# Deeper software pipeline for the pooling tail: block-sum matmul and final reduction each one slot later, with the Pool engine's buffer waits split

A Trainium2 kernel in raw Bass, reviewed for correctness before it was run.

## The reference

~~~python
import numpy as np
import jax
import jax.numpy as jnp
def _softmax(x, axis=-1):
    return jax.nn.softmax(x, axis=axis)
def _gelu(x):
    return jax.nn.gelu(x, approximate=True)
def _silu(x):
    return jax.nn.silu(x)
def _sigmoid(x):
    return jax.nn.sigmoid(x)
def _layernorm(x, axis=-1, eps=1e-05):
    m = jnp.mean(x, axis=axis, keepdims=True)
    v = jnp.var(x, axis=axis, keepdims=True)
    return (x - m) / jnp.sqrt(v + eps)
def _scatter_add(tgt, idx, src, axis=0):
    return tgt.at[idx].add(src)
def _segment_sum(src, seg, n):
    return jax.ops.segment_sum(src, seg, n)
kernel_name = 'mk_rec_standalone_d1_rec_r8_39ba68'
def setup_inputs(seed: int=0):
    np.random.seed(seed)
    _w = jnp.asarray
    def _rec_inputs():
        import jax
        import jax.numpy as jnp
        _rk = jax.random.key(seed)
        r_user_emb = -0.000608245 + 0.100131 * jax.random.normal(jax.random.fold_in(_rk, 1), (2048, 16), jnp.float32)
        r_seq1_emb = -1.33793e-05 + 0.0999936 * jax.random.normal(jax.random.fold_in(_rk, 2), (2048, 200, 16), jnp.float32)
        r_target1_emb = -0.00064186 + 0.0999588 * jax.random.normal(jax.random.fold_in(_rk, 3), (2048, 16), jnp.float32)
        r_seq2_emb = 9.72762e-06 + 0.100021 * jax.random.normal(jax.random.fold_in(_rk, 4), (2048, 200, 16), jnp.float32)
        r_target2_emb = 0.000458123 + 0.100259 * jax.random.normal(jax.random.fold_in(_rk, 5), (2048, 16), jnp.float32)
        r_seq1_len = jax.random.randint(jax.random.fold_in(_rk, 6), (2048,), 1, 201, jnp.int32)
        r_seq2_len = jax.random.randint(jax.random.fold_in(_rk, 7), (2048,), 1, 201, jnp.int32)
        return (r_user_emb, r_seq1_emb, r_target1_emb, r_seq2_emb, r_target2_emb, r_seq1_len, r_seq2_len)
    r_user_emb, r_seq1_emb, r_target1_emb, r_seq2_emb, r_target2_emb, r_seq1_len, r_seq2_len = _rec_inputs()
    def _L0_rec_setup():
        import jax, jax.numpy as jnp
        import numpy as np
        B, L, D = (512, 200, 16)
        AH1, AH2 = (16, 8)
        MH1, MH2 = (32, 16)
        def dice(x, alpha):
            p = jax.nn.sigmoid(x)
            return p * x + (1.0 - p) * alpha * x
        def din_attention(target, seq, length, p):
            t = jnp.broadcast_to(target[:, None, :], seq.shape)
            inp = jnp.concatenate([t, seq, t - seq, t * seq], axis=-1)
            h = dice(inp @ p['aW1'] + p['ab1'], p['aal1'])
            h = dice(h @ p['aW2'] + p['ab2'], p['aal2'])
            score = (h @ p['aW3'] + p['ab3'])[..., 0]
            mask = jnp.arange(L, dtype=jnp.int32)[None, :] < length[:, None]
            score = jnp.where(mask, score, 0.0)
            return jnp.einsum('bl,bld->bd', score, seq)
        def mlp(x, p):
            h = dice(x @ p['mW1'] + p['mb1'], p['mal1'])
            h = dice(h @ p['mW2'] + p['mb2'], p['mal2'])
            return jax.nn.sigmoid(h @ p['mW3'] + p['mb3'])
        key = jax.random.key(seed)
        ks = jax.random.split(key, 24)
        s = 0.01 ** 0.5
        d = {'user_emb': jax.random.normal(ks[0], (B, D)) * s, 'seq1_emb': jax.random.normal(ks[1], (B, L, D)) * s, 'target1_emb': jax.random.normal(ks[2], (B, D)) * s, 'seq2_emb': jax.random.normal(ks[3], (B, L, D)) * s, 'target2_emb': jax.random.normal(ks[4], (B, D)) * s, 'seq1_len': jax.random.randint(ks[5], (B,), 1, L + 1, dtype=jnp.int32), 'seq2_len': jax.random.randint(ks[6], (B,), 1, L + 1, dtype=jnp.int32), 'aW1': jax.random.normal(ks[7], (4 * D, AH1)) * 0.1, 'ab1': jnp.zeros((AH1,)), 'aal1': jnp.zeros((AH1,)), 'aW2': jax.random.normal(ks[8], (AH1, AH2)) * 0.1, 'ab2': jnp.zeros((AH2,)), 'aal2': jnp.zeros((AH2,)), 'aW3': jax.random.normal(ks[9], (AH2, 1)) * 0.1, 'ab3': jnp.zeros((1,)), 'mW1': jax.random.normal(ks[10], (5 * D, MH1)) * 0.1, 'mb1': jnp.zeros((MH1,)), 'mal1': jnp.zeros((MH1,)), 'mW2': jax.random.normal(ks[11], (MH1, MH2)) * 0.1, 'mb2': jnp.zeros((MH2,)), 'mal2': jnp.zeros((MH2,)), 'mW3': jax.random.normal(ks[12], (MH2, 1)) * 0.1, 'mb3': jnp.zeros((1,))}
        return d
    _L0_rec_all = _L0_rec_setup()
    _L0_rec_in = {k: v for k, v in _L0_rec_all.items() if k in ('aW1', 'ab1', 'aal1', 'aW2', 'ab2', 'aal2', 'aW3', 'ab3', 'mW1', 'mb1', 'mal1', 'mW2', 'mb2', 'mal2', 'mW3', 'mb3')}
    del _L0_rec_all
    return {'r_user_emb': r_user_emb, 'r_seq1_emb': r_seq1_emb, 'r_target1_emb': r_target1_emb, 'r_seq2_emb': r_seq2_emb, 'r_target2_emb': r_target2_emb, 'r_seq1_len': r_seq1_len, 'r_seq2_len': r_seq2_len, 'L0_rec_aW1': _L0_rec_in['aW1'], 'L0_rec_ab1': _L0_rec_in['ab1'], 'L0_rec_aal1': _L0_rec_in['aal1'], 'L0_rec_aW2': _L0_rec_in['aW2'], 'L0_rec_ab2': _L0_rec_in['ab2'], 'L0_rec_aal2': _L0_rec_in['aal2'], 'L0_rec_aW3': _L0_rec_in['aW3'], 'L0_rec_ab3': _L0_rec_in['ab3'], 'L0_rec_mW1': _L0_rec_in['mW1'], 'L0_rec_mb1': _L0_rec_in['mb1'], 'L0_rec_mal1': _L0_rec_in['mal1'], 'L0_rec_mW2': _L0_rec_in['mW2'], 'L0_rec_mb2': _L0_rec_in['mb2'], 'L0_rec_mal2': _L0_rec_in['mal2'], 'L0_rec_mW3': _L0_rec_in['mW3'], 'L0_rec_mb3': _L0_rec_in['mb3']}
def reference(r_user_emb, r_seq1_emb, r_target1_emb, r_seq2_emb, r_target2_emb, r_seq1_len, r_seq2_len, L0_rec_aW1, L0_rec_ab1, L0_rec_aal1, L0_rec_aW2, L0_rec_ab2, L0_rec_aal2, L0_rec_aW3, L0_rec_ab3, L0_rec_mW1, L0_rec_mb1, L0_rec_mal1, L0_rec_mW2, L0_rec_mb2, L0_rec_mal2, L0_rec_mW3, L0_rec_mb3):
    import jax
    import jax.numpy as jnp
    def _L0_rec_ref(user_emb, seq1_emb, target1_emb, seq2_emb, target2_emb, seq1_len, seq2_len, aW1, ab1, aal1, aW2, ab2, aal2, aW3, ab3, mW1, mb1, mal1, mW2, mb2, mal2, mW3, mb3):
        import jax, jax.numpy as jnp
        import numpy as np
        B, L, D = (512, 200, 16)
        AH1, AH2 = (16, 8)
        MH1, MH2 = (32, 16)
        def dice(x, alpha):
            p = jax.nn.sigmoid(x)
            return p * x + (1.0 - p) * alpha * x
        def din_attention(target, seq, length, p):
            t = jnp.broadcast_to(target[:, None, :], seq.shape)
            inp = jnp.concatenate([t, seq, t - seq, t * seq], axis=-1)
            h = dice(inp @ p['aW1'] + p['ab1'], p['aal1'])
            h = dice(h @ p['aW2'] + p['ab2'], p['aal2'])
            score = (h @ p['aW3'] + p['ab3'])[..., 0]
            mask = jnp.arange(L, dtype=jnp.int32)[None, :] < length[:, None]
            score = jnp.where(mask, score, 0.0)
            return jnp.einsum('bl,bld->bd', score, seq)
        def mlp(x, p):
            h = dice(x @ p['mW1'] + p['mb1'], p['mal1'])
            h = dice(h @ p['mW2'] + p['mb2'], p['mal2'])
            return jax.nn.sigmoid(h @ p['mW3'] + p['mb3'])
        p = dict(aW1=aW1, ab1=ab1, aal1=aal1, aW2=aW2, ab2=ab2, aal2=aal2, aW3=aW3, ab3=ab3, mW1=mW1, mb1=mb1, mal1=mal1, mW2=mW2, mb2=mb2, mal2=mal2, mW3=mW3, mb3=mb3)
        pool1 = din_attention(target1_emb, seq1_emb, seq1_len, p)
        pool2 = din_attention(target2_emb, seq2_emb, seq2_len, p)
        emb = jnp.concatenate([user_emb, pool1, target1_emb, pool2, target2_emb], axis=1)
        return mlp(emb, p)
    y = _L0_rec_ref(r_user_emb, r_seq1_emb, r_target1_emb, r_seq2_emb, r_target2_emb, r_seq1_len, r_seq2_len, L0_rec_aW1, L0_rec_ab1, L0_rec_aal1, L0_rec_aW2, L0_rec_ab2, L0_rec_aal2, L0_rec_aW3, L0_rec_ab3, L0_rec_mW1, L0_rec_mb1, L0_rec_mal1, L0_rec_mW2, L0_rec_mb2, L0_rec_mal2, L0_rec_mW3, L0_rec_mb3)
    return y
_drawn_inputs = setup_inputs
def setup_inputs(seed=0):
    import zlib
    import numpy as np
    out = dict(_drawn_inputs(seed))
    spreads = {'L0_rec_ab1': (0.0, 0.8),
     'L0_rec_aal1': (0.0, 0.8),
     'L0_rec_ab2': (0.0, 0.8),
     'L0_rec_aal2': (0.0, 0.8),
     'L0_rec_mb1': (0.0, 0.8),
     'L0_rec_mal1': (0.0, 0.8),
     'L0_rec_mb2': (0.0, 0.8),
     'L0_rec_mal2': (0.0, 0.8)}
    factors = {'r_user_emb': 8.0,
     'r_seq1_emb': 8.0,
     'r_target1_emb': 8.0,
     'r_seq2_emb': 8.0,
     'r_target2_emb': 8.0,
     'L0_rec_aW1': 8.0,
     'L0_rec_aW2': 8.0,
     'L0_rec_aW3': 8.0,
     'L0_rec_mW1': 8.0,
     'L0_rec_mW2': 8.0,
     'L0_rec_mW3': 8.0}
    for name, (base, spread) in spreads.items():
        noise = np.random.default_rng([zlib.crc32(name.encode()), seed]).standard_normal(out[name].shape)
        drawn = base * np.exp(spread * noise) if base else spread * noise
        out[name] = jnp.asarray(drawn.astype(out[name].dtype))
    for name, factor in factors.items():
        out[name] = (out[name] * factor).astype(out[name].dtype)
    return out
~~~

## The kernel before

This version passed the check below.

~~~python
from contextlib import ExitStack
import numpy as np
import concourse.bass as bass
from concourse import mybir
F32 = mybir.dt.float32
BF16 = mybir.dt.bfloat16
I32 = mybir.dt.int32
U16 = mybir.dt.uint16
ALU = mybir.AluOpType
ACT = mybir.ActivationFunctionType
AX_X = mybir.AxisListType.X
P = 128
B, L, D = 2048, 200, 16
AH1, AH2 = 16, 8
MH1, MH2 = 32, 16
TU = 64
NT = 2 * B // TU
NU, NI = 8, 4
NK = L // NI
KH = NK // 2
KC = 5
UC = NK * NI
COLS = NU * UC
HC = COLS // 2
BC = 2 * UC
SC = NU * KC * NI
RING = 6
PARTS = 3
CK = PARTS * NU
FC = (KH + 1) * D // 2
C_G8 = 0
C_POOL = C_G8 + 8
C_TOK = C_POOL + 32
C_Q4 = C_TOK + NK
C_JT = C_Q4 + 4
C_W3 = C_JT + 4
C_END = C_W3 + KC * P
K_R1, K_R8, K_R16, K_R32, K_SEL = 0, P, 2 * P, 3 * P, 4 * P
K_ONE8 = K_SEL + 4 * P
K_W32 = K_ONE8 + P
K_W16A = K_W32 + MH2 + 2
K_W8 = K_W16A + 2
K_W16B = K_W8 + 3
K_MW1 = K_W16B + 4 * AH1 + AH2 + 2
K_B1 = K_MW1 + MH1
K_B3 = K_B1 + AH1
K_END = K_B3 + 2
R_MW2, R_MB1 = 0, MH2
R_AL = R_MB1 + 1
R_B2, R_W3 = R_AL + 4, R_AL + 5
R_W1 = R_W3 + 1
R_W2 = R_W1 + 4 * AH1
R_W3M, R_MB2 = R_W2 + AH2, R_W2 + AH2 + 1
R_M1 = R_MB2 + 1
R_B3, R_MB3 = R_M1 + 4 * MH1, R_M1 + 4 * MH1 + 1
R_END = R_MB3 + 1
A_M1, A_1, A_M2, A_2 = range(4)
def shape_constants():
    p = np.arange(P)
    big = np.zeros((P, C_END), np.float32)
    big[:, C_G8:C_G8 + 8] = p[:, None] // 16 == np.arange(8)
    big[:, C_POOL:C_POOL + 32] = p[:, None] // 4 == np.arange(32)
    big[:, C_TOK:C_TOK + NK] = NK * (p[:, None] % 4) + np.arange(NK)
    big[:, C_Q4:C_Q4 + 4] = p[:, None] // 32 == np.arange(4)
    big[:, C_JT:C_JT + 4] = 2 * (p[:, None] // 64) + (p[:, None] // 16) % 2 == np.arange(4)
    w3 = np.zeros((P, KC, P), np.float32)
    for r in range(P):
        half, q, j = r // 64, (r // 16) % 4, (r // 8) % 2
        for kk in range(KC):
            w3[r, kk, 32 * q + 2 * (KC * half + kk) + j] = 1
    big[:, C_W3:] = w3.reshape(P, -1)
    rep = np.zeros((5 * D, K_W32), np.float32)
    rep[:8, K_ONE8:] = 1
    for at, width in ((K_R1, 1), (K_R8, 8), (K_R16, 16), (K_R32, 32)):
        rep[:width, at:at + P] = np.arange(width)[:, None] == p % width
    for p_ in range(P):
        kh, f = (p_ // 32) % 2, p_ % 16
        rep[(2 * D if kh else 0) + f, K_SEL + p_] = 1
        if kh == 0:
            rep[4 * D + f, K_SEL + P + p_] = 1
        rep[D + f, K_SEL + 2 * P + p_] = 1
        rep[3 * D + f, K_SEL + 3 * P + p_] = 1
    hot = np.zeros((CK, 4, BC), np.float32)
    for k in range(CK):
        u = k % NU
        hot[k, u // 2, (u % 2) * UC:(u % 2 + 1) * UC] = 1
    hot_bits = hot.reshape(CK, -1).astype(np.uint16) * np.uint16(0x3F80)
    return big, rep, hot_bits
def build(nc, seqs, targets, lens, heads, params, cbig, chot, y_out):
    bias_dram = nc.dram_tensor("bias_parts", (NT, CK * P), BF16).ap()
    with ExitStack() as ctx:
        def sb(name, shape, dt=F32):
            return ctx.enter_context(nc.sbuf_tensor(name, shape, dt))
        def psum(name, shape):
            return ctx.enter_context(nc.psum_tensor(name, shape, F32))
        def sem(name):
            return ctx.enter_context(nc.semaphore(name))
        big = sb("big", [P, C_END])
        par = sb("par", [5 * D, K_END])
        hot = sb("hot", [CK, 4 * BC], BF16)
        ones = sb("ones", [1, NT])
        R = sb("R", [P, R_END])
        beta = sb("beta", [P, 4])
        is_one = sb("is_one", [P, 4])
        ratio = sb("ratio", [P, 4])
        inv_beta = sb("inv_beta", [P, 4])
        oma = sb("oma", [P, 4])
        w3beta = sb("w3beta", [P, 1])
        w2beta = sb("w2beta", [P, AH2])
        w3ab = sb("w3ab", [8, 2])
        Ws = sb("Ws", [P, AH1])
        Wc = sb("Wc", [P, AH1])
        BDc = sb("BDc", [P, P])
        BD2 = sb("BD2", [P, 64])
        W3s = sb("W3s", [P, KC * P])
        M1 = sb("M1", [P, 4, P])
        M2 = sb("M2", [P, 64])
        M3 = sb("M3", [64, 4])
        tnat = sb("tnat", [P, 512])
        tT = sb("tT", [P, NT * NU])
        lens_i = sb("lens_i", [P, P], I32)
        LN = sb("LN", [P, P])
        Cres = sb("Cres", [NT, NU * P])
        C3 = sb("C3", [NT, PARTS, NU * P], BF16)
        Z = sb("Z", [P, 2, 512])
        ZT = sb("ZT", [P, 2, 512])
        pooled = sb("pooled", [P, NT * D])
        pooledT = sb("pooledT", [P, NT * D])
        X = sb("X", [P, RING, 2 * NK * D])
        cb = sb("cb", [CK, RING, P], BF16)
        XT = sb("XT", [P, 2, COLS])
        W1t = sb("W1t", [P, 2, P])
        W1c = sb("W1c", [P, 2, P])
        W1 = sb("W1", [P, 2, NU, P])
        G1 = sb("G1", [P, 2, 2, BC])
        H1 = sb("H1", [P, 2, COLS])
        G2 = sb("G2", [P, 2, 2, BC])
        H2 = sb("H2", [P, 2, HC])
        SCb = sb("SCb", [P, 2, SC])
        SR = sb("SR", [P, 2, SC])
        MK = sb("MK", [P, 2, 2 * NK], I32)
        SM = sb("SM", [P, 2, 2 * NK])
        PR = sb("PR", [P, 2, 2 * NK * D])
        PF = sb("PF", [P, 2, 2, (KH + 1) * D])
        g1 = sb("g1", [P, 512])
        h1 = sb("h1", [P, 512])
        g2 = sb("g2", [64, 512])
        h2 = sb("h2", [64, 512])
        yt = sb("yt", [4, 512])
        x1 = psum("x1", [P, 4, 512])
        x2 = psum("x2", [P, 2, 512])
        sc = psum("sc", [P, 512])
        pp = psum("pp", [P, 512])
        params_in, targets_in, heads_in, big_in, hot_in, lens_in = (
            sem(n) for n in ("params_in", "targets_in", "heads_in", "big_in", "hot_in", "lens_in"))
        x_in = [sem(f"x_in{r}") for r in range(RING)]
        cb_in = [sem(f"cb_in{r}") for r in range(RING)]
        zeroed, rep_done, rep_ready, par_ready = sem("zeroed"), sem("rep_done"), sem("rep_ready"), sem("par_ready")
        dve_chain = sem("dve_chain")
        tT_ready, bdc_ready, c_done, c_split, c_stored = sem("tT_ready"), sem("bdc_ready"), sem("c_done"), sem("c_split"), sem("c_stored")
        w23_ready, m_ready = sem("w23_ready"), sem("m_ready")
        xt_ready, w_ready, l1_done, silu1_ready, h1_ready = sem("xt_ready"), sem("w_ready"), sem("l1_done"), sem("silu1_ready"), sem("h1_ready")
        l2_done, silu2_ready, h2_ready = sem("l2_done"), sem("silu2_ready"), sem("h2_ready")
        l3_done, s_evac, st_done, ws_ready, mk_done, sm_ready = sem("l3_done"), sem("s_evac"), sem("st_done"), sem("ws_ready"), sem("mk_done"), sem("sm_ready")
        prod_ready, sum_done, pooled_done = sem("prod_ready"), sem("sum_done"), sem("pooled_done")
        w_mul, w_add = sem("w_mul"), sem("w_add")
        fold_ready, w3ab_ready = sem("fold_ready"), sem("w3ab_ready")
        zt_ready, pt_ready, head_mm, head_sig, head_gate, head_h, y_ready, y_stored = (
            sem(n) for n in ("zt_ready", "pt_ready", "head_mm", "head_sig", "head_gate", "head_h", "y_ready", "y_stored"))
        tok = big[:, C_TOK:C_TOK + NK]
        FIRST, LAST = -2, NT + 4
        LOOP0 = 5
        LOOPS = (NT - 1 - LOOP0) // RING
        LOOP1 = LOOP0 + LOOPS * RING
        def run_slots(eng, step):
            for s in range(FIRST, LOOP0):
                step(s, s)
            with eng.Fori(0, LOOPS) as n:
                for d in range(RING):
                    step(n * RING + (LOOP0 + d), LOOP0 + d, n)
            for s in range(LOOP1, LAST):
                step(s, s)
        def tile(slot, known, rnd, lag):
            return rnd is not None or 0 <= known - lag < NT, slot - lag, known - lag
        def tiles_before(t, known, rnd, n):
            return rnd is not None or known >= n
        def loads(known, rnd):
            done = 16 * (known // RING + 1)
            return done if rnd is None else rnd * 16 + done
        block = ctx.enter_context(nc.Block())
        @block.sync
        def _(sp):
            def load_x(t, r):
                sp.dma_start(X[:, r, :].rearrange("p (j c) -> p j c", j=2),
                             seqs[bass.ds(t, 1), :, :, :].rearrange("o j p c -> p (o j) c")).then_inc(x_in[r], 16)
            def load_bias(t, r):
                sp.dma_start(cb[:, r, :], bias_dram[bass.ds(t, 1), :].rearrange("o (k m) -> (o k) m", m=P)
                             ).then_inc(cb_in[r], 16)
            sp.dma_start(tnat[:], targets).then_inc(targets_in, 16)
            for t in range(RING):
                load_x(t, t)
            sp.wait_ge(c_split, PARTS)
            sp.dma_start(bias_dram[:, :], C3[:].rearrange("t a m -> t (a m)")).then_inc(c_stored, 16)
            sp.wait_ge(c_stored, 16)
            for t in range(RING):
                load_bias(t, t)
            sp.dma_start(Z[:].rearrange("p n c -> p (n c)"), heads).then_inc(heads_in, 16)
            def load(t, r):
                sp.wait_ge(prod_ready, t - (RING - 1))
                load_x(t, r)
                load_bias(t, r)
            rounds = (NT - RING) // RING
            with sp.Fori(0, rounds) as n:
                for r in range(RING):
                    load(n * RING + (RING + r), r)
            for t in range(RING * (rounds + 1), NT):
                load(t, t % RING)
            sp.wait_ge(y_ready, 1)
            sp.dma_start(y_out, yt[:]).then_inc(y_stored, 16)
            sp.wait_ge(y_stored, 16)
        @block.scalar
        def _(act):
            act.dma_start(par[:], params).then_inc(params_in, 16)
            act.dma_start(big[:], cbig).then_inc(big_in, 16)
            act.dma_start(hot[:].bitcast(U16), chot).then_inc(hot_in, 16)
            act.dma_start(lens_i[:], lens).then_inc(lens_in, 16)
            act.wait_ge(big_in, 16)
            act.wait_ge(rep_ready, 1)
            def step(slot, known, rnd=None):
                runs, t, k = tile(slot, known, rnd, 3)
                if runs:
                    act.wait_ge(l3_done, t + 1)
                    if tiles_before(t, k, rnd, 2):
                        act.wait_ge(st_done, t - 1)
                    nc.scalar.activation(SCb[:, k % 2, :].rearrange("p (k u i) -> p k u i", u=NU, i=NI),
                                         sc[:, 0:SC].rearrange("p (u k i) -> p k u i", u=NU, i=NI),
                                         ACT.Identity, bias=R[:, R_B3:R_B3 + 1]).then_inc(s_evac, 1)
                runs, t, k = tile(slot, known, rnd, 0)
                for a in range(2):
                    runs, t, k = tile(slot, known, rnd, 0)
                    if runs:
                        act.wait_ge(l1_done, 2 * t + (a + 1))
                        nc.scalar.activation(G1[:, a], x1[:, 2 * a:2 * a + 2, 0:BC], ACT.Silu).then_inc(silu1_ready, 1)
                    runs, t, k = tile(slot, known, rnd, -1)
                    if runs:
                        if a == 0:
                            act.wait_ge(w_add, t + 1)
                            if tiles_before(t, k, rnd, 2):
                                act.wait_ge(l1_done, 2 * t - 2)
                        for g in range(4 * a, 4 * a + 4):
                            nc.scalar.activation(
                                W1[:, k % 2, :, g * AH1:(g + 1) * AH1],
                                W1c[:, k % 2, :].rearrange("p (u h) -> p u h", u=NU),
                                ACT.Identity, scale=big[:, C_G8 + g:C_G8 + g + 1]).then_inc(w_ready, 1)
                runs, t, k = tile(slot, known, rnd, 1)
                if runs:
                    act.wait_ge(l2_done, t + 1)
                    if tiles_before(t, k, rnd, 2):
                        act.wait_ge(h2_ready, t - 1)
                    nc.scalar.activation(G2[:, k % 2], x2[:, :, 0:BC], ACT.Silu,
                                         bias=R[:, R_B2:R_B2 + 1]).then_inc(silu2_ready, 1)
            run_slots(act, step)
            act.wait_ge(head_mm, 1)
            nc.scalar.activation(g1[:], x1[:, 0, :], ACT.Sigmoid, bias=R[:, R_MB1:R_MB1 + 1]).then_inc(head_sig, 1)
            act.wait_ge(head_mm, 2)
            nc.scalar.activation(g2[:], x1[0:64, 1, :], ACT.Sigmoid, bias=R[0:64, R_MB2:R_MB2 + 1]).then_inc(head_sig, 1)
            act.wait_ge(head_mm, 3)
            nc.scalar.activation(yt[:], x1[0:4, 2, :], ACT.Sigmoid, bias=R[0:4, R_MB3:R_MB3 + 1]).then_inc(y_ready, 1)
        @block.vector
        def _(dve):
            count = [0]
            def chain(ins):
                count[0] += 1
                ins.then_inc(dve_chain, 1)
                dve.wait_ge(dve_chain, count[0])
            nc.vector.memset(ones[:], 1.0).then_inc(zeroed, 1)
            nc.vector.memset(PF[:], 0.0).then_inc(zeroed, 1)
            dve.wait_ge(targets_in, 16)
            nc.vector.transpose(tT[:], tnat[:]).then_inc(tT_ready, 1)
            w8 = par[0:8, K_W8:K_W8 + 3]
            dve.wait_ge(params_in, 16)
            chain(nc.vector.tensor_tensor(w3ab[:, 0:1], w8[:, 2:3], w8[:, 0:1], ALU.mult))
            nc.vector.tensor_tensor(w3ab[:, 1:2], w3ab[:, 0:1], w8[:, 1:2], ALU.mult).then_inc(w3ab_ready, 1)
            dve.wait_ge(rep_done, 1)
            nc.vector.tensor_copy(R[:], x2[:, 0, 0:R_END]).then_inc(rep_ready, 1)
            dve.wait_ge(rep_ready, 1)
            dve.wait_ge(big_in, 16)
            w1m = [R[:, R_W1 + m * AH1:R_W1 + (m + 1) * AH1] for m in range(4)]
            nc.vector.tensor_tensor(Ws[:], w1m[1], w1m[2], ALU.subtract).then_inc(ws_ready, 1)
            chain(nc.vector.tensor_tensor(Wc[:], w1m[0], w1m[2], ALU.add))
            nc.vector.tensor_tensor(BDc[:].rearrange("p (g h) -> p g h", g=8),
                                    big[:, C_G8:C_G8 + 8].unsqueeze(2).to_broadcast([P, 8, AH1]),
                                    Wc[:].unsqueeze(1).to_broadcast([P, 8, AH1]), ALU.mult).then_inc(bdc_ready, 1)
            alphas = R[:, R_AL:R_AL + 4]
            chain(nc.vector.tensor_scalar(oma[:], alphas, -1.0, 1.0, ALU.mult, ALU.add))
            chain(nc.vector.tensor_scalar(is_one[:], oma[:], 0.0, 2.0 ** -30, ALU.is_equal, ALU.mult))
            chain(nc.vector.tensor_tensor(beta[:], oma[:], is_one[:], ALU.add))
            chain(nc.vector.reciprocal(inv_beta[:], beta[:]))
            chain(nc.vector.tensor_tensor(ratio[:], alphas, inv_beta[:], ALU.mult))
            chain(nc.vector.tensor_scalar(w2beta[:], R[:, R_W2:R_W2 + AH2], beta[:, A_1:A_1 + 1], None, ALU.mult))
            nc.vector.tensor_tensor(BD2[:].rearrange("p (g h) -> p g h", g=8),
                                    big[:, C_G8:C_G8 + 8].unsqueeze(2).to_broadcast([P, 8, AH2]),
                                    w2beta[:].unsqueeze(1).to_broadcast([P, 8, AH2]),
                                    ALU.mult).then_inc(par_ready, 1)
            dve.wait_ge(c_done, 1)
            c_ps = x1[0:NT, 0:2, :].rearrange("p b c -> p (b c)")
            nc.vector.tensor_copy(C3[:, 0, :], c_ps).then_inc(c_split, 1)
            dve.wait_ge(c_split, 1)
            chain(nc.vector.tensor_tensor(Cres[:], c_ps, C3[:, 0, :], ALU.subtract))
            nc.vector.tensor_copy(C3[:, 1, :], Cres[:]).then_inc(c_split, 1)
            dve.wait_ge(c_split, 2)
            chain(nc.vector.tensor_tensor(Cres[:], Cres[:], C3[:, 1, :], ALU.subtract))
            nc.vector.tensor_copy(C3[:, 2, :], Cres[:]).then_inc(c_split, 1)
            dve.wait_ge(lens_in, 16)
            chain(nc.vector.tensor_copy(LN[:], lens_i[:]))
            chain(nc.vector.tensor_scalar(w3beta[:], R[:, R_W3:R_W3 + 1], beta[:, A_2:A_2 + 1], None, ALU.mult))
            nc.vector.tensor_scalar(W3s[:], big[:, C_W3:C_END], w3beta[:, 0:1], None,
                                    ALU.mult).then_inc(par_ready, 1)
            def step(slot, known, rnd=None):
                runs, t, k = tile(slot, known, rnd, -1)
                if runs:
                    dve.wait_ge(x_in[k % RING], loads(k, rnd))
                    if tiles_before(t, k, rnd, 2):
                        dve.wait_ge(l1_done, 2 * t - 2)
                    nc.vector.transpose(
                        XT[:, k % 2, :].rearrange("p (u k i) -> p k u i", u=NU, i=NI),
                        X[:, k % RING, :].rearrange("p (j k f) -> p k j f", j=2, f=D)).then_inc(xt_ready, 1)
                runs, t, k = tile(slot, known, rnd, 3)
                if runs:
                    dve.wait_ge(s_evac, t + 1)
                    if tiles_before(t, k, rnd, 2):
                        dve.wait_ge(sm_ready, t - 1)
                    nc.vector.transpose(SR[:, k % 2, :], SCb[:, k % 2, :]).then_inc(st_done, 1)
                    for j in range(2):
                        nc.vector.tensor_scalar(MK[:, k % 2, j * NK:(j + 1) * NK], tok, LN[:, bass.ds(t * 2 + j, 1)],
                                                -1.0, ALU.is_lt, ALU.mult).then_inc(mk_done, 1)
                    dve.wait_ge(st_done, t + 1)
                    dve.wait_ge(mk_done, 2 * t + 2)
                    nc.vector.tensor_tensor(
                        SM[:, k % 2, :].bitcast(I32).rearrange("p (j m k) -> p j m k", j=2, k=KC),
                        MK[:, k % 2, :].rearrange("p (j m k) -> p j m k", j=2, k=KC),
                        SR[:, k % 2, :].bitcast(I32).rearrange("p (k m j) -> p j m k", k=KC, j=2)[:, :, 0:2 * KC, :],
                        ALU.bitwise_and).then_inc(sm_ready, 1)
                runs, t, k = tile(slot, known, rnd, 4)
                if runs:
                    dve.wait_ge(sum_done, t + 1)
                    nc.vector.reduce_sum(pooled[:, bass.ds(t * D, D)],
                                         pp[:, 0:FC].rearrange("p (k f) -> p f k", f=D),
                                         AX_X).then_inc(pooled_done, 1)
                runs, t, k = tile(slot, known, rnd, 0)
                if runs:
                    for a in range(2):
                        dve.wait_ge(silu1_ready, 2 * t + (a + 1))
                        if a == 0 and tiles_before(t, k, rnd, 2):
                            dve.wait_ge(l2_done, t - 1)
                        nc.vector.scalar_tensor_tensor(
                            out=H1[:, k % 2, a * HC:(a + 1) * HC].rearrange("p (b c) -> p b c", b=2),
                            in0=x1[:, 2 * a:2 * a + 2, 0:BC], scalar=ratio[:, A_1:A_1 + 1], in1=G1[:, a],
                            op0=ALU.mult, op1=ALU.add).then_inc(h1_ready, 1)
                runs, t, k = tile(slot, known, rnd, 1)
                if runs:
                    dve.wait_ge(silu2_ready, t + 1)
                    if tiles_before(t, k, rnd, 2):
                        dve.wait_ge(l3_done, t - 1)
                    nc.vector.scalar_tensor_tensor(
                        out=H2[:, k % 2, :].rearrange("p (b c) -> p b c", b=2), in0=x2[:, :, 0:BC],
                        scalar=ratio[:, A_2:A_2 + 1], in1=G2[:, k % 2], op0=ALU.mult, op1=ALU.add).then_inc(h2_ready, 1)
            run_slots(dve, step)
            dve.wait_ge(heads_in, 16)
            for n in range(2):
                nc.vector.transpose(ZT[:, n, :], Z[:, n, :]).then_inc(zt_ready, 1)
            dve.wait_ge(pooled_done, NT)
            nc.vector.transpose(pooledT[:], pooled[:]).then_inc(pt_ready, 1)
            dve.wait_ge(head_sig, 1)
            chain(nc.vector.tensor_scalar(g1[:], g1[:], oma[:, A_M1:A_M1 + 1], R[:, R_AL + A_M1:R_AL + A_M1 + 1], ALU.mult, ALU.add))
            nc.vector.scalar_tensor_tensor(out=h1[:], in0=x1[:, 0, :], scalar=R[:, R_MB1:R_MB1 + 1], in1=g1[:],
                                           op0=ALU.add, op1=ALU.mult).then_inc(head_h, 1)
            dve.wait_ge(head_sig, 2)
            chain(nc.vector.tensor_scalar(g2[:], g2[:], oma[0:64, A_M2:A_M2 + 1], R[0:64, R_AL + A_M2:R_AL + A_M2 + 1],
                                          ALU.mult, ALU.add))
            nc.vector.scalar_tensor_tensor(out=h2[:], in0=x1[0:64, 1, :], scalar=R[0:64, R_MB2:R_MB2 + 1],
                                           in1=g2[:], op0=ALU.add, op1=ALU.mult).then_inc(head_h, 1)
        @block.gpsimd
        def _(pool):
            pool.wait_ge(rep_ready, 1)
            pool.wait_ge(tT_ready, 1)
            pool.wait_ge(ws_ready, 1)
            pool.wait_ge(zeroed, 2)
            def step(slot, known, rnd=None):
                runs, t, k = tile(slot, known, rnd, -2)
                if runs:
                    if tiles_before(t, k, rnd, 2):
                        pool.wait_ge(w_ready, 8 * t - 8)
                    nc.gpsimd.tensor_tensor(
                        W1t[:, k % 2, :].rearrange("p (u h) -> p u h", u=NU),
                        R[:, R_W1 + 3 * AH1:R_W1 + 4 * AH1].unsqueeze(1).to_broadcast([P, NU, AH1]),
                        tT[:, bass.ds(t * NU, NU)].unsqueeze(2).to_broadcast([P, NU, AH1]),
                        ALU.mult).then_inc(w_mul, 1)
                    pool.wait_ge(w_mul, t + 1)
                    nc.gpsimd.tensor_tensor(
                        W1c[:, k % 2, :].rearrange("p (u h) -> p u h", u=NU),
                        W1t[:, k % 2, :].rearrange("p (u h) -> p u h", u=NU),
                        Ws[:].unsqueeze(1).to_broadcast([P, NU, AH1]), ALU.add).then_inc(w_add, 1)
                if known == 0 and rnd is None:
                    for n in range(4):
                        nc.gpsimd.tensor_tensor(
                            M1[:, n, :].rearrange("p (c h) -> p c h", c=4),
                            R[:, R_M1 + n * MH1:R_M1 + (n + 1) * MH1].unsqueeze(1).to_broadcast([P, 4, MH1]),
                            big[:, C_JT:C_JT + 4].unsqueeze(2).to_broadcast([P, 4, MH1]), ALU.mult).then_inc(m_ready, 1)
                    nc.gpsimd.tensor_tensor(
                        M2[:].rearrange("p (c h) -> p c h", c=4),
                        R[:, R_MW2:R_MW2 + MH2].unsqueeze(1).to_broadcast([P, 4, MH2]),
                        big[:, C_Q4:C_Q4 + 4].unsqueeze(2).to_broadcast([P, 4, MH2]), ALU.mult).then_inc(m_ready, 1)
                    nc.gpsimd.tensor_scalar(M3[:], big[0:64, C_G8:C_G8 + 4], R[0:64, R_W3M:R_W3M + 1], None,
                                            ALU.mult).then_inc(m_ready, 1)
                runs, t, k = tile(slot, known, rnd, 3)
                if runs:
                    pool.wait_ge(sm_ready, t + 1)
                    if tiles_before(t, k, rnd, 2):
                        pool.wait_ge(sum_done, t - 1)
                    nc.gpsimd.tensor_tensor(
                        PR[:, k % 2, :].rearrange("p (c f) -> p c f", f=D), X[:, k % RING, :].rearrange("p (c f) -> p c f", f=D),
                        SM[:, k % 2, :].unsqueeze(2).to_broadcast([P, 2 * NK, D]), ALU.mult).then_inc(prod_ready, 1)
                    pool.wait_ge(prod_ready, t + 1)
                    halves = PR[:, k % 2, :].rearrange("p (j h c) -> p h j c", j=2, h=2)
                    nc.gpsimd.tensor_tensor(PF[:, k % 2, :, 0:KH * D], halves[:, 0], halves[:, 1],
                                            ALU.add).then_inc(fold_ready, 1)
            run_slots(pool, step)
        @block.tensor
        def _(pe):
            pe.wait_ge(params_in, 16)
            mm = nc.tensor.matmul
            for at, lo, hi, rows, which in ((0, K_W32, K_W16A, 32, K_R32), (R_AL + 1, K_W16A, K_W8, 16, K_R16),
                                            (R_AL + 3, K_W8, K_W16B, 8, K_R8), (R_W1, K_W16B, K_MW1, 16, K_R16)):
                mm(x2[:, 0, at:at + hi - lo], par[0:rows, which:which + P], par[0:rows, lo:hi], start=True, stop=True)
            for n in range(4):
                mm(x2[:, 0, R_M1 + n * MH1:R_M1 + (n + 1) * MH1], par[:, K_SEL + n * P:K_SEL + (n + 1) * P],
                   par[:, K_MW1:K_MW1 + MH1], start=True, stop=True)
            mm(x2[:, 0, R_B3:R_B3 + 2], par[0:1, K_R1:K_R1 + P], par[0:1, K_B3:K_B3 + 2], start=True, stop=False)
            pe.wait_ge(w3ab_ready, 1)
            mm(x2[:, 0, R_B3:R_B3 + 1], par[0:8, K_ONE8:K_ONE8 + P], w3ab[:, 1:2], start=False,
               stop=True).then_inc(rep_done, 1)
            pe.wait_ge(zeroed, 1)
            pe.wait_ge(bdc_ready, 1)
            pe.wait_ge(tT_ready, 1)
            for bank in range(2):
                mm(x1[0:NT, bank, :].rearrange("p (s h) -> p s h", h=AH1), ones[:],
                   par[0:1, K_B1:K_B1 + AH1].unsqueeze(1).to_broadcast([1, 32, AH1]), start=True, stop=False)
                for u in range(4 * bank, 4 * bank + 4):
                    last = mm(x1[0:NT, bank, (u % 4) * P:(u % 4 + 1) * P],
                              tT[:].rearrange("p (t u) -> p u t", u=NU)[:, u, :], BDc[:], start=False, stop=u % 4 == 3)
            last.then_inc(c_done, 1)
            pe.wait_ge(par_ready, 2)
            pe.wait_ge(hot_in, 16)
            pe.wait_ge(c_split, PARTS)
            def step(slot, known, rnd=None):
                runs, t, k = tile(slot, known, rnd, 0)
                if runs:
                    for a in range(2):
                        if a == 0:
                            pe.wait_ge(cb_in[k % RING], loads(k, rnd))
                            pe.wait_ge(xt_ready, t + 1)
                            pe.wait_ge(w_ready, 8 * t + 8)
                        if tiles_before(t, k, rnd, 1):
                            pe.wait_ge(h1_ready, 2 * t + (a - 1))
                        for bank in (2 * a, 2 * a + 1):
                            mm(x1[:, bank, 0:BC], cb[:, k % RING, :], hot[:, bank * BC:(bank + 1) * BC],
                               start=True, stop=False)
                            for u in (2 * bank, 2 * bank + 1):
                                last = mm(x1[:, bank, (u % 2) * UC:(u % 2 + 1) * UC], W1[:, k % 2, u, :],
                                          XT[:, k % 2, u * UC:(u + 1) * UC], start=False, stop=u % 2 == 1)
                        last.then_inc(l1_done, 1)
                runs, t, k = tile(slot, known, rnd, 1)
                if runs:
                    pe.wait_ge(h1_ready, 2 * t + 2)
                    if tiles_before(t, k, rnd, 1):
                        pe.wait_ge(h2_ready, t)
                    hv = H1[:, k % 2, :].rearrange("p (u c) -> p u c", u=NU)
                    for v in range(2):
                        for half in range(2):
                            last = mm(x2[64 * half:64 * half + 64, v, 0:BC].rearrange("p (u c) -> p u c", u=4), BD2[:],
                                      hv[:, 4 * v:4 * v + 4, half * KH * NI:(half + 1) * KH * NI], start=True, stop=True)
                    last.then_inc(l2_done, 1)
                runs, t, k = tile(slot, known, rnd, 2)
                if runs:
                    pe.wait_ge(h2_ready, t + 1)
                    if tiles_before(t, k, rnd, 1):
                        pe.wait_ge(s_evac, t)
                    hv = H2[:, k % 2, :].rearrange("p (u k c) -> p k u c", u=NU, k=KC)
                    for kk in range(KC):
                        last = mm(sc[:, 0:SC].rearrange("p (u c) -> p u c", u=NU), W3s[:, kk * P:(kk + 1) * P],
                                  hv[:, kk], start=kk == 0, stop=kk == KC - 1)
                    last.then_inc(l3_done, 1)
                runs, t, k = tile(slot, known, rnd, 3)
                if runs:
                    pe.wait_ge(fold_ready, t + 1)
                    if tiles_before(t, k, rnd, 1):
                        pe.wait_ge(pooled_done, t)
                    for c in range(4):
                        last = mm(pp[32 * c:32 * c + 32, 0:FC], big[:, C_POOL:C_POOL + 32],
                                  PF[:, k % 2, c // 2, (c % 2) * FC:(c % 2 + 1) * FC], start=True, stop=True)
                    last.then_inc(sum_done, 1)
            run_slots(pe, step)
            pe.wait_ge(m_ready, 6)
            pe.wait_ge(zt_ready, 2)
            for n in range(2):
                mm(x1[:, 0, :], M1[:, n, :], ZT[:, n, :], start=n == 0, stop=False)
            pe.wait_ge(pt_ready, 1)
            for n in range(2):
                last = mm(x1[:, 0, :], M1[:, 2 + n, :], pooledT[:, n * 512:(n + 1) * 512], start=False, stop=n == 1)
            last.then_inc(head_mm, 1)
            pe.wait_ge(head_h, 1)
            mm(x1[0:64, 1, :], M2[:], h1[:], start=True, stop=True).then_inc(head_mm, 1)
            pe.wait_ge(head_h, 2)
            mm(x1[0:4, 2, :], M3[:], h2[:], start=True, stop=True).then_inc(head_mm, 1)
def kernel(**inputs):
    import concourse.bacc as bacc
    from concourse.bass_utils import run_bass_kernel_spmd
    a = {k.removeprefix("L0_rec_"): np.asarray(v) for k, v in inputs.items()}
    big, rep, hot = shape_constants()
    params = np.zeros((5 * D, K_END), np.float32)
    params[:, :K_W32] = rep
    w1 = a["aW1"].reshape(4, D, AH1)
    def put(at, *columns):
        for c in columns:
            c = c.reshape(len(c), -1)
            params[:len(c), at:at + c.shape[1]] = c
            at += c.shape[1]
    put(K_W32, a["mW2"], a["mb1"], a["mal1"])
    put(K_W16A, a["aal1"], a["mal2"])
    put(K_W8, a["aal2"], a["ab2"], a["aW3"])
    put(K_W16B, *w1, a["aW2"], a["mW3"], a["mb2"])
    put(K_MW1, a["mW1"])
    put(K_B1, a["ab1"][None])
    put(K_B3, a["ab3"], a["mb3"])
    targets = np.concatenate([a["r_target1_emb"], a["r_target2_emb"]])
    lens = np.concatenate([a["r_seq1_len"], a["r_seq2_len"]])
    heads = np.zeros((2, 2, 32, 2, NT // 2, D), np.float32)
    of_tile = [v.reshape(NT // 2, 2, 32, D).transpose(1, 2, 0, 3)
               for v in (a["r_user_emb"], a["r_target1_emb"], a["r_target2_emb"])]
    heads[:, 0, :, 0], heads[:, 1, :, 0], heads[:, 0, :, 1] = of_tile
    arrays = {
        "seqs": np.concatenate([a["r_seq1_emb"], a["r_seq2_emb"]]).reshape(NT, 2, P, NK * D),
        "targets": targets.reshape(NT // 4, 4, 2, 4, NU, D).transpose(3, 1, 4, 0, 2, 5).reshape(P, 512),
        "lens": np.repeat(lens.reshape(NT * 2, 32).T, NI, axis=0),
        "heads": heads.reshape(P, 2 * 512),
        "params": params, "cbig": big, "chot": hot,
    }
    arrays = {k: np.ascontiguousarray(v) for k, v in arrays.items()}
    nc = bacc.Bacc("TRN2", target_bir_lowering=False, num_devices=1)
    args = [nc.dram_tensor(f"in_{k}", v.shape, mybir.dt.from_np(v.dtype), kind="ExternalInput").ap()
            for k, v in arrays.items()]
    y = nc.dram_tensor("y", (4, 512), F32, kind="ExternalOutput").ap()
    build(nc, *args, y)
    r = run_bass_kernel_spmd(nc, [{f"in_{k}": v for k, v in arrays.items()}], core_ids=[0])
    return r.results[0]["y"].reshape(2, 2, NT // 4, 32).transpose(2, 1, 0, 3).reshape(B, 1)
~~~

## The change

The pooling matmuls move from lag 3 to lag 4 and the reduction of their result from lag 4 to lag 5, so the TensorEngine no longer waits in the same slot for the Pool engine's product and fold. On the Pool engine the product's buffer wait is now only for the earlier fold that read its `PR` buffer. The wait for the earlier matmul moves down to the fold, which is what overwrites `PF`. One more drain slot, `LAST = NT + 5`, lets the last tile reach the reduction.

~~~diff
--- before.py
+++ after.py
@@ -167,9 +167,9 @@
         fold_ready, w3ab_ready = sem("fold_ready"), sem("w3ab_ready")
         zt_ready, pt_ready, head_mm, head_sig, head_gate, head_h, y_ready, y_stored = (
             sem(n) for n in ("zt_ready", "pt_ready", "head_mm", "head_sig", "head_gate", "head_h", "y_ready", "y_stored"))
         tok = big[:, C_TOK:C_TOK + NK]
-        FIRST, LAST = -2, NT + 4
+        FIRST, LAST = -2, NT + 5
         LOOP0 = 5
         LOOPS = (NT - 1 - LOOP0) // RING
         LOOP1 = LOOP0 + LOOPS * RING
         def run_slots(eng, step):
@@ -340,9 +340,9 @@
                         SM[:, k % 2, :].bitcast(I32).rearrange("p (j m k) -> p j m k", j=2, k=KC),
                         MK[:, k % 2, :].rearrange("p (j m k) -> p j m k", j=2, k=KC),
                         SR[:, k % 2, :].bitcast(I32).rearrange("p (k m j) -> p j m k", k=KC, j=2)[:, :, 0:2 * KC, :],
                         ALU.bitwise_and).then_inc(sm_ready, 1)
-                runs, t, k = tile(slot, known, rnd, 4)
+                runs, t, k = tile(slot, known, rnd, 5)
                 if runs:
                     dve.wait_ge(sum_done, t + 1)
                     nc.vector.reduce_sum(pooled[:, bass.ds(t * D, D)],
                                          pp[:, 0:FC].rearrange("p (k f) -> p f k", f=D),
@@ -416,13 +416,15 @@
                 runs, t, k = tile(slot, known, rnd, 3)
                 if runs:
                     pool.wait_ge(sm_ready, t + 1)
                     if tiles_before(t, k, rnd, 2):
-                        pool.wait_ge(sum_done, t - 1)
+                        pool.wait_ge(fold_ready, t - 1)
                     nc.gpsimd.tensor_tensor(
                         PR[:, k % 2, :].rearrange("p (c f) -> p c f", f=D), X[:, k % RING, :].rearrange("p (c f) -> p c f", f=D),
                         SM[:, k % 2, :].unsqueeze(2).to_broadcast([P, 2 * NK, D]), ALU.mult).then_inc(prod_ready, 1)
                     pool.wait_ge(prod_ready, t + 1)
+                    if tiles_before(t, k, rnd, 2):
+                        pool.wait_ge(sum_done, t - 1)
                     halves = PR[:, k % 2, :].rearrange("p (j h c) -> p h j c", j=2, h=2)
                     nc.gpsimd.tensor_tensor(PF[:, k % 2, :, 0:KH * D], halves[:, 0], halves[:, 1],
                                             ALU.add).then_inc(fold_ready, 1)
             run_slots(pool, step)
@@ -490,9 +492,9 @@
                     for kk in range(KC):
                         last = mm(sc[:, 0:SC].rearrange("p (u c) -> p u c", u=NU), W3s[:, kk * P:(kk + 1) * P],
                                   hv[:, kk], start=kk == 0, stop=kk == KC - 1)
                     last.then_inc(l3_done, 1)
-                runs, t, k = tile(slot, known, rnd, 3)
+                runs, t, k = tile(slot, known, rnd, 4)
                 if runs:
                     pe.wait_ge(fold_ready, t + 1)
                     if tiles_before(t, k, rnd, 1):
                         pe.wait_ge(pooled_done, t)
~~~

## The check

The check is the build for the chip, then a run in the instruction-level simulator with its race detector on. The run must end, and the outputs must be finite and agree with the reference within bounds. The ways it can end:

A. it passes
B. a data race: two accesses to the same memory (SBUF, PSUM or DRAM) that nothing orders, a PSUM bank conflict among them
C. a semaphore race: a wait that different increments can meet, or an increment or clear that is not ordered with a wait and can change what the wait sees
D. deadlock or hang: instructions wait on each other for ever, whether the build finds the cycle, the simulator stops, or the run times out
E. NaN or inf turns up in an output or on the way
F. wrong values: finite, but they differ from the reference by more than the check allows
G. a read of memory that was never written or still holds another tile's data, or an access out of bounds
H. the build refuses the kernel: no space, an operand or instruction that the hardware rules do not allow, or a check of the builder such as low-precision accumulation
I. the chip stops the program with an error

## The review, before the run

**Slot arithmetic.** `NT` = 64, `LOOP0` = 5, `LOOPS` = 9 and `LOOP1` = 59. At slot 5 the new lag 5 gives tile 0, so no looped step touches a negative tile. At slot 68 it gives tile 63, so all 64 `pooled_done` increments occur. Ring and parity indices stay right because each round advances by six.

**Deadlock.** In slot s, Pool's fold of tile s-3 waits for the sum of tile s-5, which PE issues in slot s-1. PE's sum in slot s waits for `fold_ready` of tile s-4 (Pool, slot s-1) and for the reduction of tile s-5. DVE does that reduction in slot s, after PE's slot s-1. No cycle was found.

**`PR`.** The product of tile t overwrites what fold t-2 read, and `pool.wait_ge(fold_ready, t - 1)` covers it. Safe.

**`PF`.** Fold t overwrites what the sum of t-2 read. `pool.wait_ge(sum_done, t - 1)` now stands just before the fold. Safe, and the zeroed pad is never overwritten.

**`pp`.** PE waits `pooled_done, t`; DVE waits `sum_done, t + 1`. Safe.

**`X`, `cb`.** Reloads wait for `prod_ready`, and that product follows the tile's transpose and layer matmuls. Safe.

**`SR`, `MK`, `SCb`, `sc`, `H1`, `H2`, `G1`, `G2`, `W1`.** Their waits are unchanged and name their own readers or a later step on the same chain. Safe.

**`SM`: the place that deserves the least trust.** DVE writes `SM[:, k % 2, :]` for tile t in slot t+3. Pool's product of tile t-2 reads the same half. The DVE lag-3 block waits only on `s_evac`, `sm_ready`, `st_done` and `mk_done`, and none of these says that Pool has read `SM`.

Before the change the order was indirect. In slot t+2 the lag-4 reduction waited for the sum of tile t-2, which follows fold t-2 and product t-2. At lag 5 the reduction in slot t+2 is for tile t-3, so that cover is one tile short.

In most slots another path remains. DVE first waits for `x_in` of tile t+4, and SP issued that load after `sp.wait_ge(prod_ready, t - (RING - 1))`. For tile t+4 that is `prod_ready` ≥ t-1, so product t-2 is finished. This covers t = 2 to 59.

In slot 63 the lag -1 block would be tile 64 and does not run. There t = 60 and DVE needs product 58. What it has seen is:
- `x_in` for tile 63 proves `prod_ready` ≥ 58, so products through 57.
- The reduction in slot 62 is for tile 57, so `sum_done` ≥ 58.
- `s_evac` for tile 60 follows `l3_done` from PE slot 62. PE's last fold wait before that was for tile 57, in slot 61; the wait for fold 58 comes after the layer-3 matmuls.
- The ACT path includes `w_add` for tile 63, which Pool issues in slot 61 before product 58.

Nothing orders product 58's read before the write for tile 60. Tiles 61, 62 and 63 have the same hole against products 59, 60 and 61.

The hole is also real in time. The product covers 1600 fp32 elements; at the two-input rate of about 2.6 cycles per element in the Trainium skill's "GPSIMD Engine Reference", that is about 3.5 µs. In slot 66 DVE has neither a transpose of `X` nor layer work left. After the sum of tile 60 it does one reduction, a small transpose, the masks and the `SM` write, while Pool has just begun product 61 on that same half. A detector that follows semaphore order should report it before any value is compared.

**Numerics.** The arithmetic is untouched. If the race went unreported, the last tiles could get scores belonging to a later tile.

Chances: A 6%, B 88%, C 1%, D 2%, E 0.5%, F 2%, G 0.3%, H 0.1%, I 0.1%.

Forecast: B

## The result

The version failed with a data race.

~~~text
RaceCondition: Single-core race (core 0)
WRITE(SM) without proper synchronization with prior op READ(SM) which is Pool instruction #256, but this WRITE is only synchronized with Pool instructions through #255.
Prior Instruction I-1382 :  PL TensorTensor wait:S[fold_ready]>=57 out=[dt.float32@PR_set:[[3200, 128], [1, 1600]]] in=[dt.float32@X_set+6400:[[9600, 128], [1, 1600]], dt.float32@SM_set:[[200, 128], [1, 100], [0, 16]]] op=AluOpType.mult  update:S[prod_ready]++1
Current Instruction I-1106 : DVE TensorTensor wait:S[mk_done]>=122 out=[dt.int32@SM_set:[[200, 128], [1, 100]]] in=[dt.int32@MK_set:[[200, 128], [1, 100]], dt.int32@SR_set:[[320, 128], [1, 2], [2, 10], [32, 5]]] op=AluOpType.bitwise_and  update:S[sm_ready]++1
~~~

## The repair

A later version passed the same check. Against the failing version:

~~~diff
--- before.py
+++ after.py
@@ -336,6 +336,8 @@
                                                 -1.0, ALU.is_lt, ALU.mult).then_inc(mk_done, 1)
                     dve.wait_ge(st_done, t + 1)
                     dve.wait_ge(mk_done, 2 * t + 2)
+                    if tiles_before(t, k, rnd, 2):
+                        dve.wait_ge(prod_ready, t - 1)
                     nc.vector.tensor_tensor(
                         SM[:, k % 2, :].bitcast(I32).rearrange("p (j m k) -> p j m k", j=2, k=KC),
                         MK[:, k % 2, :].rearrange("p (j m k) -> p j m k", j=2, k=KC),
~~~

## Why

**The two accesses.** The message names its tiles through its waits. The DVE write carries `mk_done>=122`; the code waits `2 * t + 2`, so t = 60. The Pool read carries `fold_ready>=57`; the code waits `t - 1`, so t = 58. The operand `X_set+6400` agrees, because 58 % `RING` is 4 and 4 × 1600 = 6400. Both tiles are even, so both use half 0 of `SM`. DVE stores the masked scores of tile 60 over the bytes that Pool's product of tile 58 reads.

**What ordered them before.** No wait in DVE's lag-3 block says that Pool has read `SM`. The block waits on `s_evac`, `sm_ready`, `st_done` and `mk_done`. Two indirect paths supplied the order.

- The reduction at lag 4 ran on DVE in slot 62 for tile 58 and waited for its sum. That sum follows fold 58, which follows product 58. DVE writes `SM` for tile 60 in slot 63, later in its own stream.
- PE's sum at lag 3 ran in slot 61 for tile 58 and waited for fold 58. The layer-3 matmuls of tile 60 came in slot 62. DVE learned of them through `l3_done` and `s_evac`.

**What the change removed.** `runs, t, k = tile(slot, known, rnd, 5)` turns slot 62's reduction into that of tile 57. On PE, `tile(slot, known, rnd, 4)` makes slot 61's sum that of tile 57; the wait for fold 58 now follows the layer-3 matmuls of tile 60. By the code, either lag change alone would have left one path standing (not run). The split of Pool's waits concerns `PR` and `PF`, and the extra slot in `LAST` only drains the pipeline. Neither makes this race.

**Why the report comes so late.** Through tile 59 a third path holds. In the same slot DVE waits for `x_in` of tile t+4, and from tile 6 on SP issues each load after `sp.wait_ge(prod_ready, t - (RING - 1))`. For tile t+4 that asks for t-1 products, which includes product t-2. Tile 59 uses the load of tile 63. Tile 60 would need a load of tile 64, which does not exist. The load of tile 63 proves only products through 57, one short.

**The repair.** Before the `SM` write it adds, for t ≥ 2:

`dve.wait_ge(prod_ready, t - 1)`

For t = 60 that asks for 59 increments, so product 58 has completed. The wait names the actual reader and holds for every tile, independently of any lag or load. It cures the race rather than hiding it. It adds no cycle: DVE in slot s waits for a product that Pool issues in slot s-2, from scores DVE wrote in that same slot s-2. The repair is these two lines, and the deeper pipeline stays as it was.

**Not settled.** The run reports only tile 60. By the code tiles 61, 62 and 63 have the same hole, but no report shows them. The report shows a missing order, not that the accesses overlapped in time or that a value changed. The Pool instruction numbers 255 and 256 are not derived here.

## On a chip

It could do harm: the Trainium skill's "Trainium Architecture — The Big Picture" says that engines run in parallel and that unsynchronised concurrent access to the same memory is a real hazard. If DVE overtook Pool, part of a product would use the scores of the tile two later, giving finite wrong pooled values in the last tiles. Whether the timing on a chip lets that happen is shown by nothing above.

## The review in hindsight

The forecast was right in letter, buffer and tile. What decided it was asking, for a buffer the diff never touches, which wait proves its reader done: "none of these says that Pool has read `SM`". The review then followed the remaining path to its end: "In slot 63 the lag -1 block would be tile 64 and does not run." Tile 60 against product 58 is exactly the pair in the message.

One gap is in the account of the old version. Apart from the load path, the review credits only the lag-4 reduction with the earlier order. PE's lag-3 sum gave a second path through `l3_done` and `s_evac`. The review did check that path in the new code ("PE's last fold wait before that was for tile 57"), so the forecast did not suffer. It did not say, though, that moving PE's sum had removed a cover too.

## What to carry to other kernels

When a pipeline stage moves to a later slot, list every buffer whose reuse was ordered through that stage's waits, including buffers the diff does not name. For each one, find a wait on the real reader's semaphore. Where the order rests on another stage, such as a prefetch, follow it into the drain slots: a stage that runs ahead stops first, and its cover stops with it.
